# A change to a kernel

A Trainium2 kernel in raw Bass. Each change is traced through the code before it is run; then its result is given, and at the end why.

## The inputs

The reference program's inputs, by name, type and shape:

~~~text
L0_attn_x: float32 [4, 512, 128]
L0_attn_W_qkv: float32 [4, 128, 3072]
L0_attn_W_r: float32 [4, 128, 1024]
L0_attn_W_o: float32 [4, 1024, 128]
L0_attn_u: float32 [16, 64]
L0_attn_v: float32 [16, 64]
L0_attn_ln1_g: float32 [4, 128]
L0_attn_ln1_b: float32 [4, 128]
L0_attn_W_ff1: float32 [4, 128, 512]
L0_attn_b_ff1: float32 [4, 512]
L0_attn_W_ff2: float32 [4, 512, 128]
L0_attn_b_ff2: float32 [4, 128]
L0_attn_ln2_g: float32 [4, 128]
L0_attn_ln2_b: float32 [4, 128]
L0_ffn_gate_wi: float32 [128, 512]
L0_ffn_gate_bi: float32 [512]
L0_ffn_gate_wo: float32 [512, 128]
L0_ffn_gate_bo: float32 [128]
L0_ffn_exp_wi: float32 [8, 128, 512]
L0_ffn_exp_bi: float32 [8, 512]
L0_ffn_exp_wo: float32 [8, 512, 128]
L0_ffn_exp_bo: float32 [8, 128]
L0_c: float32 [4, 128]
L0_wmod: float32 [128, 768]
~~~

## The kernel

This version passes the check below. Parts that the changes do not touch are left out, as marked.

~~~python
import collections
from contextlib import ExitStack
import numpy as np
import concourse.bass as bass
from concourse import mybir
# ... lines 6 to 11 stand in the diff
P = 128
EPS = 1e-5
SELU_SCALE = 1.0507009873554805
SELU_ALPHA = 1.6732632423543772
def wait_alone(engine, signal, value):
    engine.wait_ge(signal, value)
    engine.nop(nofuse=True)
def places(fills, first_bank):
    on, found = [0, 0], {}
    for n, key in enumerate(fills):
        bank = (n + first_bank) % 2
        on[bank] += 1
# ... lines 24 to 30 stand in the diff
    DH = 64
# ... lines 32 to 38 stand in the diff
    QS = DH ** -0.5
    HEADS = 2 * PAIRS
    STEPS = PAIRS * KT
    LAST = PAIRS - 1
    QR = 32
# ... lines 44 to 55 left out
    FIRST, FIRST_ON = places([("kr", i) for i in range(L * PAIRS)] + [("c", 0), ("k", 0), ("q", 0), ("v", 0)], 0)
    BODY, BODY_ON = places([key for keys in FILLS_AT for key in keys], len(FIRST) % 2)
    END, END_ON = places([("h1", 0)] + [("f1", f) for f in range(FT)] + [("f2", 0), ("f2", 1)], 0)
    FILLS = len(BODY)
    ITEMS = L * B
# ... lines 61 to 67 stand in the diff
    with ctx:
        def sb(name, shape, dt=F32):
            return ctx.enter_context(nc.sbuf_tensor(name, shape, dt))
        def ps(name, banks=1):
            return ctx.enter_context(nc.psum_tensor(name, [P, banks * 512], F32))
        def sem(name):
            return ctx.enter_context(nc.semaphore(name))
        X = sb("X", [P, NT * D])
        H = sb("H", [P, (B + 1) * KT * D])
        HTC = sb("HTC", [P, S])
        MOD = sb("MOD", [P, B, 3 * D])
        CT = sb("CT", [P, B])
        CE = sb("CE", [P, B])
# ... lines 81 to 91 stand in the diff
        QL = sb("QL", [P, 2, S], F32R)
        KH = sb("KH", [P, 2, S], F32R)
        KL = sb("KL", [P, 2, S], F32R)
        KR = sb("KR", [P, 2, S])
        KS = sb("KS", [P, S])
        QF = sb("QF", [P, S])
        ONE = sb("ONE", [P, P], F32R)
        CRP = sb("CRP", [P, 2, S], F32R)
        WC = sb("WC", [P, L, HEADS])
        VV = sb("VV", [P, 4, KT, P])
        PR = sb("PR", [P, 4, 2, S])
        TR = sb("TR", [P, 2, KT, 2 * KT, KT, QR])
        PT = sb("PT", [P, 2, KT, 2, KT, P])
        VEC = sb("VEC", [P, 2, S])
        F = sb("F", [P, FT, S])
        Y = sb("Y", [P, KT, D])
        Z = sb("Z", [P, KT, D])
        YT = sb("YT", [P, S])
        ST = sb("ST", [P, NT, 6])
        MV = sb("MV", [P, NT, 2])
        VE = sb("VE", [P, NT])
        RS = sb("RS", [P, NT])
        HALF = sb("HALF", [P, NT])
        MIN = sb("MIN", [P, 4, 2])
        SUM = sb("SUM", [P, 4, 2])
        RC = sb("RC", [P, 4, 2])
        tr0 = TR[:, 0].rearrange("p a b c d -> p (a b c d)")
        tr1 = TR[:, 1].rearrange("p a b c d -> p (a b c d)")
        pt0 = PT[:, 0].rearrange("p a b c d -> p (a b c d)")
        pr = PR[:, :, :, :].rearrange("p a b c -> p (a b c)")
        WR = tr0.rearrange("p (l n) -> p l n", l=L)
        RT = tr1[:, 0:S]
        KRS = PT[:, :].rearrange("p s i h k n -> p (s i h k n)").rearrange("p (l a n) -> p l a n", l=2, a=PAIRS)
        UV = pr[:, 0:2 * HD].rearrange("p (a b) -> p a b", a=2)
# ... lines 126 to 153 stand in the diff
        FB = [SB[i // 2][:, i % 2 * 512:i % 2 * 512 + 512] for i in range(4)]
        ld_x, ld_c, ld_k, ld_moe, ld_ewo = (sem(n) for n in ("ld_x", "ld_c", "ld_k", "ld_moe", "ld_ewo"))
        ld_w = [sem(f"w{i}") for i in range(3)]
        ld_r = sem("ld_r")
        ld_kr = [sem(f"kr{i}") for i in range(2)]
        ld_o, ld_wo, ld_rt, ld_h = (sem(n) for n in ("ld_o", "ld_wo", "ld_rt", "ld_h"))
        ld_t = [sem(f"t{i}") for i in range(2)]
        ident_ok = sem("ident_ok")
        dve_ok = sem("dve_ok")
        var_ok, rstd_ok = sem("var_ok"), sem("rstd_ok")
        exp_c, cb_ok, mod_ok, mod_in = sem("exp_c"), sem("cb_ok"), sem("mod_ok"), sem("mod_in")
        norm_ok, tr_ok, tr_in = sem("norm_ok"), sem("tr_ok"), sem("tr_in")
        wc_ok, htc_ok, zero_ok = sem("wc_ok"), sem("htc_ok"), sem("zero_ok")
        ks_ok, kh_ok, k_ok, ql_ok = (sem(n) for n in ("ks_ok", "kh_ok", "k_ok", "ql_ok"))
        th_ok, c_out = sem("th_ok"), sem("c_out")
        kr_out = [sem(f"kr_out{i}") for i in range(2)]
        terms_d = nc.dram_tensor("key_terms", [L, PAIRS, 4, S], F32).ap()
        kr_d = nc.dram_tensor("keys_of_positions", [L, P, PAIRS, S], F32).ap()
        fill_ok = sem("fill_ok")
        bank_in = [sem(f"bank{i}_in") for i in range(2)]
        score_ok, min_ok, exp_ok, rec_ok, prob_ok = (sem(n) for n in ("score_ok", "min_ok", "exp_ok", "rec_ok", "prob_ok"))
        turn_ok = sem("turn_ok")
        mv_in = [[sem(f"mv{i}{half}_in") for half in "ab"] for i in range(2)]
# ... lines 177 to 184 stand in the diff
            return it * (FILLS // 2) + (FIRST_ON[k] + 1)
        def item_before(it):
            return ((it + (B - 1)) & (B - 1)) + (it < 1)
        def on_act_probs(n):
            return n % KT == 2
# ... lines 190 to 195 left out
        def _(sp):
            xt = x_d.rearrange("b (t p) d -> p (b t) d", p=P)
            ot = out_d.rearrange("b (t p) d -> p b t d", p=P)
            sp.dma_start(CT[:, :], c_d).then_inc(ld_c, 16)
            sp.dma_start(WM[:, :], wmod_d).then_inc(ld_c, 16)
            sp.dma_start(X[:, :].rearrange("p (t d) -> p t d", d=D), xt).then_inc(ld_x, 16)
# ... lines 202 to 259 left out
            def load_item(l, it, nl, before={}, after={}):
                steps = sp.snap(it * STEPS)
                pairs = sp.snap(it * PAIRS)
                for p in range(PAIRS):
                    if p in before:
                        before[p]()
                    if p == 5:
                        wait_alone(sp, fill_ok, fills_before(it) + BODY["h1", 0][0])
                        wait_alone(sp, h2_ok, it + 1)
                        sp.dma_start(Y[:, :, :].rearrange("p a b -> p (a b)"), H[:, bass.ts(sp.snap((it + 1) & (B - 1)), S)]).then_inc(ld_h, 16)
                    wait_alone(sp, turn_ok, steps + (p * KT + 2))
                    wait_alone(sp, pv_ok, pairs + (p + 1))
                    move(p - 1)
                    wait_alone(sp, score_ok, steps * 2 + (p + 1) * KT * 2)
# ... lines 274 to 290 stand in the diff
                next_o(l, it)
                with sp.Fori(1, B - 1) as b:
                    load_item(l, sp.snap(l * B + b), l)
                it = sp.snap(l * B + (B - 1))
                nl = sp.snap((l + 1) & (L - 1))
                load_item(l, it, nl, after={1: lambda: next_w(nl, it, 0), 4: lambda: next_w(nl, it, 1)})
                next_w(nl, it, 2)
            sp.wait_ge(turn_ok, ITEMS * STEPS + 2)
            sp.wait_ge(pv_ok, ITEMS * PAIRS + 1)
            move(LAST)
            sp.wait_ge(ld_kr[0], 16 * (2 + ITEMS * PAIRS // 2))
            sp.wait_ge(ld_kr[1], 16 * (1 + ITEMS * PAIRS // 2))
            for i in range(2):
# ... lines 304 to 319 stand in the diff
            pool.wait_ge(ident_ok, 1)
            nc.gpsimd.affine_select(out=ident[:, :], in_=ident[:, :], compare_op=ALU.not_equal, fill=1.0, base=0,
# ... lines 322 to 327 stand in the diff
            def rstd(n, tiles):
                pool.wait_ge(var_ok, n)
                nc.gpsimd.tensor_tensor(RS[:, 0:tiles], VE[:, 0:tiles], HALF[:, 0:tiles], ALU.pow).then_inc(rstd_ok, 1)
            def sum_k(p, pairs, loads, table, on_bank):
                _, k, m = table["k", p]
                wait_alone(pool, ld_kr[p % 2], loads + (p // 2 + 1) * 16)
                wait_alone(pool, bank_in[k], on_bank[k] + m)
                nc.gpsimd.tensor_tensor(KS[:, :], KS[:, :], KR[:, p % 2, :], ALU.add).then_inc(ks_ok, 1)
# ... lines 336 to 338 left out
            def low_k(p, pairs):
                wait_alone(pool, kh_ok, pairs + (p + 1))
                nc.gpsimd.tensor_tensor(KL[:, p % 2, :], KS[:, :], KH[:, p % 2, :].bitcast(F32), ALU.subtract).then_inc(k_ok, 1)
            def low_q(p, table, on_bank):
                _, k, m = table["q", p]
                wait_alone(pool, bank_in[k], on_bank[k] + m)
                nc.gpsimd.tensor_tensor(QL[:, p % 2, :], QF[:, :], QH[:, p % 2, :].bitcast(F32), ALU.subtract).then_inc(ql_ok, 1)
            def probs(n, steps):
                wait_alone(pool, rec_ok, steps + (n + 2))
                for h in range(2):
                    pr = PR[:, n % 4, h, :]
                    last = nc.gpsimd.tensor_scalar(pr, pr, RC[:, n % 4, h:h + 1], 1.0, ALU.mult, ALU.mult)
# ... lines 351 to 395 left out
                            affine(i, it, slot, params)
            probs(STEPS - 1, (ITEMS - 1) * STEPS)
            rstd(2 * L * B + 2, KT)
            for i in range(2):
                affine(i, ITEMS, B - 1, (L + 1) * (16 * LOADS_O))
# ... lines 401 to 407 stand in the diff
            nc.scalar.activation(CE[:, :], CT[:, :], ACT.Exp, scale=-1.0).then_inc(exp_c, 1)
            def take_fill(key, table, fills, pairs):
                kind, p = key
                n, k, _ = table[key]
                bank = PJ[k]
                act.wait_ge(fill_ok, fills + n)
                if kind == "k":
                    if table is BODY:
                        wait_alone(act, k_ok, pairs + p)
                    nc.scalar.mul(KS[:, :], bank[:, :], -QS).then_inc(bank_in[k], 1)
                elif kind == "q":
# ... lines 419 to 422 left out
                    nc.scalar.activation(QF[:, :], bank[:, :], ACT.Identity, bias=U[:, c:c + 1]).then_inc(bank_in[k], 1)
# ... lines 424 to 448 left out
            with act.Fori(0, ITEMS) as it:
# ... lines 450 to 452 left out
                for n in range(STEPS):
# ... lines 454 to 458 left out
                    for h in range(2):
                        nc.scalar.activation(PR[:, n % 4, h, :], SB[n % 2][:, h * 512:h * 512 + 512], ACT.Exp,
                                             bias=MIN[:, n % 4, h:h + 1], scale=-1.0, accum_out=SUM[:, n % 4, h:h + 1]
# ... lines 462 to 465 left out
                    if on_act_probs(n - 1):
                        act.wait_ge(rec_ok, steps + (n + 1))
                        for h in range(2):
                            pr = PR[:, (n - 1) % 4, h, :]
                            ins = nc.scalar.mul(pr, pr, RC[:, (n - 1) % 4, h:h + 1])
                        ins.then_inc(act_ok, 1)
            for p in range(PAIRS, PAIRS + 3):
                take_vec(p - 3, (ITEMS - 1) * PAIRS)
# ... lines 474 to 489 stand in the diff
            def norm_stats(src, tiles, link, n):
                for t in range(tiles):
                    last = v.bn_stats(ST[:, t, :], src[:, t * D:(t + 1) * D])
                link(last)
                for t in range(tiles):
                    last = v.bn_aggr(MV[:, t, :], ST[:, t, :])
                link(last)
                v.tensor_scalar(VE[:, 0:tiles], MV[:, 0:tiles, 1], EPS, None, ALU.add).then_inc(var_ok, 1)
                wait_alone(dve, rstd_ok, n)
            def normalise(dst, src, tiles, link):
                for t in range(tiles):
                    last = v.tensor_scalar(dst[:, t * D:(t + 1) * D], src[:, t * D:(t + 1) * D], MV[:, t, 0:1],
                                           RS[:, t:t + 1], ALU.subtract, ALU.mult)
                link(last)
            def row(ap):
                return ap.unsqueeze(1).to_broadcast([P, KT, D])
            def tk(ap):
                return ap.rearrange("p (t d) -> p t d", d=D)
            def chain(base):
                n = [0]
                def link(ins):
                    n[0] += 1
                    ins.then_inc(dve_ok, 1)
                    if isinstance(base, int):
                        dve.wait_ge(dve_ok, base + n[0])
                    else:
                        wait_alone(dve, dve_ok, base + n[0])
                return link, n
# ... lines 518 to 585 left out
            LINKS = 4
# ... lines 587 to 635 left out
            _, k, _ = FIRST["c", 0]
# ... lines 637 to 640 left out
            with dve.Fori(0, ITEMS) as it:
# ... lines 642 to 647 left out
                links = dve.snap(it * LINKS + before)
# ... lines 649 to 658 left out
                assert n1[0] == LINKS, n1
            reciprocals(STEPS - 1, (ITEMS - 1) * STEPS)
            for n in range(STEPS - 2, STEPS):
                turn(n, (ITEMS - 1) * (STEPS - PAIRS), (ITEMS - 1) * PAIRS, (ITEMS - 1) * (PAIRS // 2 * MOVED))
# ... lines 663 to 669 stand in the diff
            end = (ITEMS + 1) * LINKS + before + B - 1
            def bank_total(table, key):
                return on_bank_before(table[key][1], ITEMS) + table[key][2]
            for n in (0, 1, 2, 3, 4, 7, 5, 6, 8):
                finish(n, ITEMS, B - 1, link, END, fills_before(ITEMS))
# ... lines 675 to 758 stand in the diff
            def mod_rows(n):
                for b in range(B):
                    i = n * B + b
                    if i >= 2:
                        pe.wait_ge(mod_in, i - 1)
                    mm(PJ[b % 2][:, 0:3 * D], CB[:, b, :], WM[:, n * 3 * D:(n + 1) * 3 * D], start=True, stop=True
                       ).then_inc(mod_ok, 1)
            def transposes(bank, src):
                for t in range(KT):
                    last = nc.tensor.transpose(bank[:, t * P:(t + 1) * P], src[:, t * P:(t + 1) * P], ident[:, :])
# ... lines 769 to 772 left out
            def part(key, table, fills, on_bank):
                kind, p = key
                n, k, m = table[key]
                bank = PJ[k]
                pe.wait_ge(bank_in[k], on_bank[k] + (m - 1))
                if kind in ("q", "k"):
                    c = (0 if kind == "q" else HD) + p % PAIRS * P
                    ins = mm(bank[:, :], WQKV[:, c:c + P], HTC[:, :], start=True, stop=True)
                elif kind == "v":
                    c = 2 * HD + p % PAIRS * P
                    for q in range(KT):
                        ins = mm(bank[:, q * P:(q + 1) * P], HTC[:, q * P:(q + 1) * P], WQKV[:, c:c + P],
                                 start=True, stop=True)
                elif kind == "kr":
                    l, p = divmod(p, PAIRS)
                    ins = mm(bank[:, :], WR[:, l, p * P:(p + 1) * P], RT[:, :], start=True, stop=True)
# ... lines 789 to 898 left out
            pe.wait_ge(ld_o, (L + 1) * 16 * LOADS_O)
            for key in END:
                if key[0] == "h1":
                    pe.wait_ge(h1_ok, ITEMS + 1)
                if key == ("f1", 0):
                    _, j, c = END["h1", 0]
                    pe.wait_ge(bank_in[j], on_bank[j] + c)
                part(key, END, fills_before(ITEMS), on_bank)
            for k in range(2):
                pe.wait_ge(bank_in[k], on_bank_before(k, ITEMS) + END_ON[k])
            mod_rows(1)
            for b in range(B):
                pe.wait_ge(norm_ok, B + b + 1)
                if b >= 2:
# ... lines 913 to 945 stand in the diff
    a = {k: np.asarray(x) for k, x in inputs.items()}
    B, S, D = a["L0_attn_x"].shape
    L = a["L0_attn_W_qkv"].shape[0]
    FT = a["L0_attn_b_ff1"].shape[1] // P
    E = a["L0_ffn_exp_bi"].shape[0]
# ... lines 951 to 953 left out
    enc = np.concatenate([np.sin(ang), np.cos(ang)], axis=-1).astype(np.float32)
    g = lambda n: a["L0_" + n]
    arrays = [
        g("attn_x"), g("attn_W_qkv"), g("attn_W_r"), g("attn_W_o"),
        g("attn_u").reshape(-1, P).T, np.stack([g("attn_u").reshape(-1), g("attn_v").reshape(-1)]),
# ... lines 959 to 965 stand in the diff
    sent, args = {}, []
    for i, x in enumerate(arrays):
        x = np.ascontiguousarray(x)
        sent[f"in_{i}"] = x
        args.append(nc.dram_tensor(f"in_{i}", x.shape, mybir.dt.from_np(x.dtype), kind="ExternalInput").ap())
# ... lines 971 to 974 left out
~~~

## The check

Each version is built for the chip and then run in the instruction-level simulator with its race detector on. The run must end, and the outputs must be finite and agree with the reference within bounds. A version can fail by a data race, a semaphore race, a deadlock, NaN or inf, wrong values, a read of memory that it has not written, or a refusal by the build. The simulator fills memory that was never written with NaN and refuses most reads of bytes that still belong to an earlier tile. The race detector takes semaphore waits and drains, with what follows from them, as order. Queue order serves between TensorE's matmuls and transposes, except in the row-tile case below; on another engine it does not order a compute instruction's write after an earlier compute instruction's read, whatever the distance. It also counts as data races, when nothing orders them, two engines on one PSUM bank and 32-partition quadrant, reads included; two matmuls from different row tiles of one tiling mode into one bank and quadrant; and two Pool instructions in which different Q7 cores both read or both write the same 16 partitions, the cores being counted from each operand's start partition. A wait on an engine's compute instruction covers its earlier compute instructions. Most reads of SBUF or PSUM bytes last written under another tensor's name are refused, padding included.

## Change 1, to the kernel above

~~~diff
--- before.py
+++ after.py
@@ -6,6 +6,7 @@
 F32 = mybir.dt.float32
 F32R = mybir.dt.float32r
 U32 = mybir.dt.uint32
+I32 = mybir.dt.int32
 ALU = mybir.AluOpType
 ACT = mybir.ActivationFunctionType
 AX_X = mybir.AxisListType.X
@@ -24,7 +25,7 @@
         found[key] = (n + 1, bank, on[bank])
     return found, on
 def adaln_block(nc, x_d, wqkv_d, wr_d, wo_d, u_d, uv_d, ln1g_d, ln1b_d, wf1_d, bf1_d, wf2_d, bf2_d, ln2g_d, ln2b_d,
-                gwi_d, gbi_d, gwo_d, gbo_d, ewi_d, ebi_d, ewo_d, ebo_d, c_d, wmod_d, rt_d, out_d):
+                gwi_d, gbi_d, gwo_d, gbo_d, ew_d, ewo_d, c_d, wmod_d, rt_d, out_d):
     B, S, D = x_d.shape
     L, _, QKV = wqkv_d.shape
     HD = QKV // 3
@@ -32,7 +33,7 @@
     PAIRS = HD // P
     DF = wf1_d.shape[2]
     FT = DF // P
-    E = ewi_d.shape[0]
+    E, _, WW = ew_d.shape
     KT = S // P
     NT = B * KT
     STEPS = PAIRS * 2 * KT
@@ -61,7 +62,13 @@
     assert FILLS % 2 == 0 and len(FIRST) % 2 == 0 and PAIRS % 2 == 0
     assert B & (B - 1) == 0 and L & (L - 1) == 0 and FT == 4
     LOG_B = B.bit_length() - 1
-    UNITS = E + 1
+    GT = 2 * P
+    CAPACITY = NT * P
+    GROUPS = (2 * NT * P - E) // GT + E
+    RW = 2 * D + 4
+    NOWHERE = 2.0 ** 17
+    THRESHOLDS = CAPACITY // GT
+    CLEARED = (E * CAPACITY + 2 * GT) // ITEMS * RW // P
     LNP = 5
     LOADS_O = 8
     ctx = ExitStack()
@@ -81,11 +88,12 @@
         CB = sb("CB", [P, B, P])
         WM = sb("WM", [P, 6 * D])
         WQKV = sb("WQKV", [P, QKV])
-        WO = sb("WO", [P, PAIRS, D])
-        WF1 = sb("WF1", [P, DF])
-        WF2 = sb("WF2", [P, FT, D])
+        WP = sb("WP", [P, PAIRS * D + DF + FT * D + LNP * D])
+        WO = WP[:, 0:PAIRS * D].rearrange("p (a d) -> p a d", d=D)
+        WF1 = WP[:, PAIRS * D:PAIRS * D + DF]
+        WF2 = WP[:, PAIRS * D + DF:PAIRS * D + DF + FT * D].rearrange("p (a d) -> p a d", d=D)
+        LN = WP[:, PAIRS * D + DF + FT * D:].rearrange("p (n d) -> p n d", d=D)
         BF1 = sb("BF1", [P, FT])
-        LN = sb("LN", [P, LNP, D])
         U = sb("U", [P, PAIRS])
         ident = sb("ident", [P, P])
         QH = sb("QH", [P, 2, S], F32R)
@@ -126,28 +134,47 @@
         WRV = pr[:, 2 * HD:3 * HD]
         TERM_HIGH, TERM_LOW = (F[0:L * HEADS, n, :].bitcast(F32R) for n in range(2))
         EWO = tr0.rearrange("p (e f d) -> p e f d", e=E, f=FT)
-        EWI = pr.rearrange("p (e f) -> p e f", e=E)
+        WT = pr[:, 0:4 * WW].rearrange("p (s c) -> p s c", s=4)
         HID = PT[:, 1].rearrange("p a b c d -> p (a b c d)").rearrange("p (s f n) -> p s f n", s=2, f=FT)
         HT = pt0[:, 0:B * S]
         EX = pt0[:, B * S:B * S + FT * S].rearrange("p (f n) -> p f n", f=FT)
         RL = F
-        ACC = Z
+        ROW = [at[:, 0:2 * KT * RW].rearrange("p (t k c) -> p t k c", t=KT, k=2) for at in (WQKV, WP)]
+        GR = WQKV[:, 0:8 * RW].rearrange("p (s h c) -> p s h c", s=4, h=2)
+        HIDG = HID.rearrange("p s f n -> p s (f n)")[:, :, 0:FT * GT].rearrange("p s (f n) -> p s f n", f=FT)
+        XT = YT[:, :].rearrange("p (s n) -> p s n", s=2)
+        OUTR = Z[:, :, :].rearrange("p (s h) d -> p s h d", s=2)
         GWI = tr1[:, 0:DF]
         GWO = tr1[:, DF:DF + FT * D].rearrange("p (f d) -> p f d", f=FT)
         at = DF + FT * D
-        EBO = tr1[:, at:at + E * D].rearrange("p (e d) -> p e d", e=E)
-        at += E * D
         GBO = tr1[:, at:at + D]
         GBI = tr1[:, at + D:at + D + FT]
         at += D + FT
-        EBI = tr1[:, at:at + E * FT].rearrange("p (e f) -> p e f", e=E)
+        def small(*shape):
+            nonlocal at
+            n = int(np.prod(shape))
+            flat = tr1[:, at:at + n]
+            at += n
+            names = "abcd"[:len(shape)]
+            return flat.rearrange(f"p ({' '.join(names)}) -> p {' '.join(names)}", **dict(zip(names, shape)))
+        BEFORE, ONES = small(P), small(P)
+        HIT, SEEN, MARK = small(2, KT * 2, E), small(2, 2 * KT + 1, E), small(KT * 2, E)
+        RANK, SPOT, SPOTU = small(KT, E), small(KT * 2), small(B, KT * 2).bitcast(U32)
+        BASE, FIRST_BASE, COUNT, ENDS = small(E), small(E), small(E), small(E)
+        STEP, EDGE, UPTO, WORK = small(THRESHOLDS), small(E, THRESHOLDS), small(E, E), small(E, E)
+        NTH, PLACE = small(GROUPS), small(2)
+        PAST, PICK = small(GROUPS, E), small(GROUPS, E)
+        WHO, SINCE, LEFT, FROM = small(GROUPS), small(GROUPS), small(GROUPS), small(GROUPS)
+        REAL, SPARE = small(GROUPS, 2), small(GROUPS, 2)
+        KEEP, TRASH, DEST = (small(GROUPS, 2).bitcast(U32) for n in range(3))
+        TABLE = small(2, GROUPS).bitcast(I32)
+        assert at <= 8 * KT * P
         TOP = sb("TOP", [P, KT, 8])
         TIX = sb("TIX", [P, KT, 8], U32)
         TIF = sb("TIF", [P, KT, 8])
-        W12 = sb("W12", [P, KT, 2, E])
         WS = sb("WS", [P, KT, 2])
-        WG = sb("WG", [P, KT, E])
         IOTA = sb("IOTA", [P, E])
+        ZERO = sb("ZERO", [P, CLEARED // 5])
         SB = [ps(f"SB{i}", 2) for i in range(2)]
         PVB, OAC = ps("PVB"), ps("OAC")
         PJ = [ps(f"PJ{i}") for i in range(2)]
@@ -177,8 +204,15 @@
         act_ok = sem("act_ok")
         pv_ok, vec_in, o_ok, o_in = (sem(n) for n in ("pv_ok", "vec_in", "o_ok", "o_in"))
         yn_ok, ys_ok, h1_ok, zn_ok, zs_ok, h2_ok = (sem(n) for n in ("yn_ok", "ys_ok", "h1_ok", "zn_ok", "zs_ok", "h2_ok"))
-        e1_ok, ee_ok, er_ok, et_ok, eh_ok, e2_ok, ey_ok, fin_ok, st_out = (
-            sem(n) for n in ("e1_ok", "ee_ok", "er_ok", "et_ok", "eh_ok", "e2_ok", "ey_ok", "fin_ok", "st_out"))
+        e1_ok, ee_ok, er_ok, et_ok, eh_ok, e2_ok, ey_ok, st_out = (
+            sem(n) for n in ("e1_ok", "ee_ok", "er_ok", "et_ok", "eh_ok", "e2_ok", "ey_ok", "st_out"))
+        x_ok, const_ok, pj_in, seen_ok, rk_ok, rk_in, row_ok, mark_ok, spot_ok = (
+            sem(n) for n in ("x_ok", "const_ok", "pj_in", "seen_ok", "rk_ok", "rk_in", "row_ok", "mark_ok", "spot_ok"))
+        table_ok, xt_ok, sum_out, x_out, clear_out = (sem(n) for n in ("table_ok", "xt_ok", "sum_out", "x_out", "clear_out"))
+        rows_out = [sem(f"rows{i}_out") for i in range(2)]
+        ld_g = [sem(f"g{i}") for i in range(4)]
+        rows_d = nc.dram_tensor("expert_rows", [E * CAPACITY + 2 * GT, RW], F32).ap()
+        sums_d = nc.dram_tensor("sums", [NT * P + GT, D], F32).ap()
         def fills_before(it):
             return it * FILLS + len(FIRST)
         def on_bank_before(k, it):
@@ -274,17 +308,25 @@
                     load_terms(l if p + 2 < PAIRS else nl, (p + 2) % PAIRS)
                     wait_alone(sp, ks_ok, pairs + (p + 2))
                     load_kr(l if p + 3 < PAIRS else nl, (p + 3) % PAIRS)
+                    if p == 5:
+                        clear(it)
                     if p in after:
                         after[p]()
             def next_w(l, it, i):
                 wait_alone(sp, fill_ok, fills_before(it) + (i and BODY["v", (4, LAST)[i - 1]][0]))
                 load_w(l, i)
+            def clear(it):
+                n = (E * CAPACITY + 2 * GT) // ITEMS
+                sp.dma_start(rows_d[bass.ds(sp.snap(it * n), n), :].rearrange("r c -> (r c)").rearrange("(p n) -> p n", p=P
+                                                                                                        ).rearrange("p (a n) -> p a n", a=5),
+                             ZERO[:, :].unsqueeze(1).to_broadcast([P, 5, CLEARED // 5])).then_inc(clear_out, 16)
             def next_wo(l, it):
                 wait_alone(sp, o_ok, it + 1)
                 load_wo(l)
             def next_o(l, it):
                 wait_alone(sp, h2_ok, it + 2)
                 load_o(l)
+            sp.wait_ge(ident_ok, 4)
             with sp.Fori(0, L) as l:
                 it = sp.snap(l * B)
                 load_item(l, it, l, {2: lambda: next_wo(l, it)})
@@ -304,16 +346,28 @@
                 sp.wait_ge(ld_t[i], 16 * (1 + ITEMS * PAIRS // 2))
             sp.wait_ge(o_ok, ITEMS + 1)
             for dst, src in ((GWI, gwi_d), (GWO, gwo_d.rearrange("(a p) d -> p a d", p=P)), (GBI, gbi_d),
-                             (EBI, ebi_d), (GBO, gbo_d.partition_broadcast(P)),
-                             (EBO, ebo_d.rearrange("e d -> (e d)").partition_broadcast(P).rearrange("p (e d) -> p e d", e=E))):
+                             (GBO, gbo_d.partition_broadcast(P))):
                 sp.dma_start(dst, src).then_inc(ld_moe, 16)
-            sp.dma_start(EWI, ewi_d.rearrange("e p f -> p e f")).then_inc(ld_ewo, 16)
             for e in range(E):
                 sp.dma_start(EWO[:, e], ewo_d[e].rearrange("(a p) d -> p a d", p=P)).then_inc(ld_ewo, 16)
-            for g in range(B):
-                sp.wait_ge(fin_ok, g + 1)
-                sp.dma_start(ot[:, g], X[:, g * S:(g + 1) * S].rearrange("p (t d) -> p t d", d=D)).then_inc(st_out, 16)
-            sp.wait_ge(st_out, 16 * B)
+            sp.wait_ge(clear_out, 16 * ITEMS)
+            sp.wait_ge(x_ok, B)
+            sp.dma_start(sums_d[NT * P:, :].rearrange("(h p) d -> p h d", p=P), ZERO[:, 0:2 * D].rearrange("p (h d) -> p h d", h=2)).then_inc(x_out, 16)
+            sp.dma_start(sums_d[0:NT * P, :].rearrange("(t p) d -> p t d", p=P), X[:, :].rearrange("p (t d) -> p t d", d=D)
+                         ).then_inc(x_out, 16)
+            sp.wait_ge(table_ok, 1)
+            for i in range(2):
+                sp.wait_ge(rows_out[i], 16 * 2 * KT * (B // 2))
+            for i in range(GROUPS):
+                if i >= 4:
+                    sp.wait_ge(ey_ok, i - 3)
+                e = sp.value_load(TABLE[0:1, 0, i:i + 1], min_val=0, max_val=E - 1)
+                sp.dma_start(WT[:, i % 4, :], ew_d[bass.ds(e, 1)].rearrange("o p c -> p (o c)")).then_inc(ld_g[i % 4], 16)
+                at = sp.value_load(TABLE[0:1, 1, i:i + 1], min_val=0, max_val=E * CAPACITY)
+                sp.dma_start(GR[:, i % 4], rows_d[bass.ds(at, GT), :].rearrange("(h p) c -> p h c", p=P)).then_inc(ld_g[i % 4], 16)
+            sp.wait_ge(sum_out, 32 * GROUPS)
+            sp.dma_start(out_d.rearrange("b s d -> (b s) d"), sums_d[0:NT * P, :]).then_inc(st_out, 16)
+            sp.wait_ge(st_out, 16)
         @block.gpsimd
         def _(pool):
             nc.gpsimd.memset(ident[:, :], 0.0).then_inc(ident_ok, 1)
@@ -322,6 +376,7 @@
                                     pattern=[[-1, P]], channel_multiplier=1).then_inc(ident_ok, 1)
             nc.gpsimd.iota(IOTA[:, :], [[1, E]], base=0, channel_multiplier=0,
                            allow_small_or_imprecise_dtypes=True).then_inc(ident_ok, 1)
+            nc.gpsimd.memset(ZERO[:, :], 0.0)
             nc.gpsimd.memset(HALF[:, :], -0.5).then_inc(ident_ok, 1)
             nc.gpsimd.memset(tr1[:, S:], 0.0)
             pool.wait_ge(ident_ok, 4)
@@ -401,7 +456,51 @@
             rstd(2 * L * B + 3, KT)
             for i in range(2, 4):
                 affine(i, ITEMS, B - 1, (L + 1) * (16 * LOADS_O))
+            pool.wait_ge(o_ok, ITEMS + 1)
+            nc.gpsimd.memset(ONES, 1.0).then_inc(const_ok, 1)
+            pool.wait_ge(const_ok, 1)
+            nc.gpsimd.affine_select(out=BEFORE, in_=ONES, compare_op=ALU.is_gt, fill=0.0, base=0,
+                                    pattern=[[1, P]], channel_multiplier=-1).then_inc(const_ok, 1)
+            nc.gpsimd.iota(NTH, [[1, GROUPS]], base=0, channel_multiplier=0, allow_small_or_imprecise_dtypes=True)
+            nc.gpsimd.iota(PLACE, [[P, 2]], base=0, channel_multiplier=1, allow_small_or_imprecise_dtypes=True).then_inc(const_ok, 1)
             rstd(2 * L * B + 4, NT)
+            for i in range(3):
+                pool.wait_ge(ld_w[i], 16 * (L + 1))
+            def copies(b):
+                pool.wait_ge(norm_ok, B + b + 1)
+                if b >= 2:
+                    pool.wait_ge(rows_out[b % 2], 16 * 2 * KT)
+                h = H[:, b * S:(b + 1) * S].rearrange("p (t d) -> p t d", d=D)
+                nc.gpsimd.memset(ROW[b % 2][:, :, :, 2 * D + 1:], 0.0)
+                for k in range(2):
+                    nc.gpsimd.tensor_copy(ROW[b % 2][:, :, k, 0:D], h)
+                nc.gpsimd.iota(ROW[b % 2][:, :, :, 2 * D].bitcast(U32), [[P, KT], [0, 2]], base=b * S, channel_multiplier=1
+                               ).then_inc(mark_ok, 1)
+            for b in range(2):
+                copies(b)
+            for b in range(B):
+                pool.wait_ge(mark_ok, b + 1)
+                pool.wait_ge(row_ok, b + 1)
+                pool.wait_ge(spot_ok, b + 1)
+                for t in range(KT):
+                    for k in range(2):
+                        i = t * 2 + k
+                        pool.indirect_dma_start(
+                            out=rows_d, out_offset=bass.IndirectOffsetOnAxis(ap=SPOTU[:, b, i:i + 1], axis=0),
+                            in_=ROW[b % 2][:, t, k, :], in_offset=None, bounds_check=E * CAPACITY - 1, oob_is_err=False
+                        ).then_inc(rows_out[b % 2], 16)
+                if b + 2 < B:
+                    copies(b + 2)
+            pool.wait_ge(x_out, 32)
+            for i in range(GROUPS):
+                pool.wait_ge(ey_ok, i + 1)
+                if i >= 1:
+                    pool.wait_ge(sum_out, 32 * i)
+                for h in range(2):
+                    pool.indirect_dma_start(
+                        out=sums_d, out_offset=bass.IndirectOffsetOnAxis(ap=DEST[:, i, h:h + 1], axis=0),
+                        in_=OUTR[:, i % 2, h, :], in_offset=None, bounds_check=NT * P + GT - 1, oob_is_err=True,
+                        compute_op=ALU.add).then_inc(sum_out, 16)
         @block.scalar
         def _(act):
             act.wait_ge(ld_c, 32)
@@ -474,16 +573,24 @@
             for key in END:
                 if on_act(key):
                     take_fill(key, END, fills_before(ITEMS), 0)
-            act.wait_ge(ld_moe, 16 * 6)
-            with act.Fori(0, B) as g:
-                tiles = act.snap(g * (UNITS * FT))
-                for j in range(UNITS * FT):
-                    u, f = divmod(j, FT)
-                    bias = GBI[:, f:f + 1] if u == 0 else EBI[:, u - 1, f:f + 1]
-                    act.wait_ge(e1_ok, tiles + (j + 1))
-                    act.wait_ge(eh_ok, tiles + (j + 1))
-                    nc.scalar.activation(EX[:, j % 4, :], FB[j % 4][:, :], ACT.Exp, bias=bias).then_inc(ee_ok, 1)
-                    nc.scalar.activation(RL[:, j % 4, :], FB[j % 4][:, :], ACT.Relu, bias=bias).then_inc(er_ok, 1)
+            act.wait_ge(ld_moe, 16 * 4)
+            for j in range(B * FT):
+                f = j % FT
+                act.wait_ge(e1_ok, j + 1)
+                act.wait_ge(eh_ok, j + 1)
+                nc.scalar.activation(EX[:, j % 4, :], FB[j % 4], ACT.Exp, bias=GBI[:, f:f + 1]).then_inc(ee_ok, 1)
+                nc.scalar.activation(RL[:, j % 4, :], FB[j % 4], ACT.Relu, bias=GBI[:, f:f + 1]).then_inc(er_ok, 1)
+            for i in range(GROUPS):
+                for half in range(2):
+                    j = B * FT + 2 * i + half
+                    act.wait_ge(e1_ok, j + 1)
+                    act.wait_ge(eh_ok, j + 1)
+                    for kind, out, signal in ((ACT.Exp, EX, ee_ok), (ACT.Relu, RL, er_ok)):
+                        for c in range(2):
+                            cols = slice(c * GT, (c + 1) * GT)
+                            ins = nc.scalar.activation(out[:, j % 4, cols], FB[j % 4][:, cols], kind,
+                                                       bias=WT[:, i % 4, DF + 2 * half + c:DF + 2 * half + c + 1])
+                        ins.then_inc(signal, 1)
         @block.vector
         def _(dve):
             v = nc.vector
@@ -663,7 +770,7 @@
             def add_branch(b):
                 x, branch = tk(X[:, b * S:(b + 1) * S]), tk(H[:, b * S:(b + 1) * S])
                 link(v.tensor_tensor(branch, branch, row(MOD[:, b, 2 * D:3 * D]), ALU.mult))
-                return v.tensor_tensor(x, x, branch, ALU.add)
+                v.tensor_tensor(x, x, branch, ALU.add).then_inc(x_ok, 1)
             link, n1 = chain(ITEMS * LINKS + before)
             for b in range(B - 1):
                 add_branch(b)
@@ -675,84 +782,148 @@
             wait_alone(dve, h2_ok, ITEMS + 2)
             link, n2 = chain(end)
             dve.wait_ge(dve_ok, end)
-            link(add_branch(B - 1))
+            add_branch(B - 1)
+            dve.wait_ge(x_ok, B)
             take_mod(1)
             modulated(2 * L * B + 4, link)
             take_transposed()
             dve.wait_ge(tr_in, B)
             signed_gate(link)
-            before2 = end + n2[0]
-            dve.wait_ge(ld_moe, 16 * 6)
+            dve.wait_ge(ld_moe, 16 * 4)
             dve.wait_ge(ident_ok, 4)
-            for signal, n in ((er_ok, 4), (eh_ok, 4), (ey_ok, 1)):
+            dve.wait_ge(const_ok, 3)
+            for signal, n in ((er_ok, 4), (eh_ok, 4)):
                 dve.sem_inc(signal, n)
-            TILES = UNITS * FT
-            y, acc = Y[:, :, :], ACC[:, :, :]
-            GLINKS = 8 + UNITS - 1
-            with dve.Fori(0, B) as g:
-                tiles = dve.snap(g * TILES)
-                links = dve.snap(g * GLINKS + before2)
-                link, n3 = chain(links)
-                def capped(j):
-                    dve.wait_ge(ee_ok, tiles + (j + 1))
-                    e = EX[:, j % 4, :]
-                    v.tensor_scalar(e, e, 1.0, -1.0, ALU.min, ALU.add).then_inc(et_ok, 1)
-                def selu(j):
-                    u, f = divmod(j, FT)
-                    if u >= 2 and f == 0:
-                        dve.wait_ge(e2_ok, g * UNITS + (u - 1))
-                    wait_alone(dve, et_ok, tiles + (j + 1))
-                    dve.wait_ge(er_ok, tiles + (j + 5))
-                    v.scalar_tensor_tensor(out=HID[:, u % 2, f, :], in0=EX[:, j % 4, :], scalar=SELU_ALPHA,
-                                           in1=RL[:, j % 4, :], op0=ALU.mult, op1=ALU.add).then_inc(eh_ok, 1)
-                def top2():
-                    for t in range(KT):
-                        last = v.max(TOP[:, t, :], Y[:, t, :])
-                    link(last)
-                    for t in range(KT):
-                        last = v.max_index(TIX[:, t, :], TOP[:, t, :], Y[:, t, :])
-                    link(last)
-                    v.tensor_copy(TIF[:, :, :], TIX[:, :, :])
-                    link(v.tensor_tensor(WS[:, :, 0:1], TOP[:, :, 0:1], TOP[:, :, 1:2], ALU.add))
-                    link(v.reciprocal(WS[:, :, 1:2], WS[:, :, 0:1]))
-                    link(v.tensor_tensor(TOP[:, :, 0:2], TOP[:, :, 0:2], WS[:, :, 1:2].to_broadcast([P, KT, 2]), ALU.mult))
-                    for t in range(KT):
-                        for k in range(2):
-                            last = v.tensor_scalar(W12[:, t, k, :], IOTA[:, :], TIF[:, t, k:k + 1], TOP[:, t, k:k + 1],
-                                                   ALU.is_equal, ALU.mult)
-                    link(last)
-                    link(v.tensor_tensor(WG[:, :, :], W12[:, :, 0, :], W12[:, :, 1, :], ALU.add))
-                def take_out(u):
-                    dve.wait_ge(e2_ok, g * UNITS + (u + 1))
-                    bias = GBO[:, :] if u == 0 else EBO[:, u - 1, :]
-                    ins = v.scalar_tensor_tensor(out=y, in0=tk(PJ[u % 2][:, :]), scalar=SELU_SCALE, in1=row(bias),
-                                                 op0=ALU.mult, op1=ALU.add)
-                    ins.then_inc(ey_ok, 1)
-                    wait_alone(dve, ey_ok, g * UNITS + (u + 2))
-                    if u == 0:
-                        top2()
-                        return
-                    for t in range(KT):
-                        w = WG[:, t, u - 1:u]
-                        if u == 1:
-                            last = v.tensor_scalar(ACC[:, t, :], Y[:, t, :], w, None, ALU.mult)
-                        else:
-                            last = v.scalar_tensor_tensor(out=ACC[:, t, :], in0=Y[:, t, :], scalar=w,
-                                                          in1=ACC[:, t, :], op0=ALU.mult, op1=ALU.add)
-                    link(last)
-                for j in range(TILES):
+            v.tensor_scalar(STEP, IOTA[:, 0:THRESHOLDS], float(GT), None, ALU.mult)
+            v.tensor_scalar(FIRST_BASE, IOTA[:, :], float(CAPACITY), -NOWHERE, ALU.mult, ALU.add)
+            v.tensor_scalar(BASE, IOTA[:, :], float(CAPACITY), -NOWHERE, ALU.mult, ALU.add)
+            v.memset(SEEN.rearrange("p a b c -> p (a b c)"), 0.0)
+            link(v.tensor_tensor(UPTO, IOTA[:, :].unsqueeze(2).to_broadcast([P, E, E]),
+                                 IOTA[:, :].unsqueeze(1).to_broadcast([P, E, E]), ALU.is_ge))
+            y = Y[:, :, :]
+            def capped(j):
+                dve.wait_ge(ee_ok, j + 1)
+                e = EX[:, j % 4, :]
+                v.tensor_scalar(e, e, 1.0, -1.0, ALU.min, ALU.add).then_inc(et_ok, 1)
+            def selu(j, hidden):
+                wait_alone(dve, et_ok, j + 1)
+                dve.wait_ge(er_ok, j + 5)
+                v.scalar_tensor_tensor(out=hidden, in0=EX[:, j % 4, :], scalar=SELU_ALPHA,
+                                       in1=RL[:, j % 4, :], op0=ALU.mult, op1=ALU.add).then_inc(eh_ok, 1)
+            def gate_tiles(b):
+                for f in range(FT):
+                    j = b * FT + f
                     capped(j)
-                    if j >= 1:
-                        selu(j - 1)
-                    if j % FT == FT - 1 and j >= 2 * FT - 1:
-                        take_out(j // FT - 1)
-                selu(TILES - 1)
-                take_out(UNITS - 1)
-                gate = MOD[:, :, :].rearrange("p b d -> p (b d)")[:, bass.ts(g * 3 + 2, D)]
-                link(v.tensor_tensor(acc, acc, gate.unsqueeze(1).to_broadcast([P, KT, D]), ALU.mult))
-                x = X[:, bass.ts(g, S)]
-                v.tensor_tensor(x, x, ACC[:, :, :].rearrange("p a b -> p (a b)"), ALU.add).then_inc(fin_ok, 1)
-                assert n3[0] == GLINKS, n3
+                    if f >= 1:
+                        selu(j - 1, HID[:, b % 2, f - 1, :])
+                if b >= 2:
+                    dve.wait_ge(e2_ok, b - 1)
+                selu(b * FT + FT - 1, HID[:, b % 2, FT - 1, :])
+            def best_two(b):
+                dve.wait_ge(e2_ok, b + 1)
+                v.scalar_tensor_tensor(out=y, in0=tk(PJ[b % 2][:, :]), scalar=SELU_SCALE, in1=row(GBO),
+                                       op0=ALU.mult, op1=ALU.add).then_inc(pj_in, 1)
+                wait_alone(dve, pj_in, b + 1)
+                for t in range(KT):
+                    last = v.max(TOP[:, t, :], Y[:, t, :])
+                link(last)
+                for t in range(KT):
+                    last = v.max_index(TIX[:, t, :], TOP[:, t, :], Y[:, t, :])
+                link(last)
+                link(v.tensor_copy(TIF[:, :, :], TIX[:, :, :]))
+                hit = HIT[:, b % 2].rearrange("p (t k) e -> p t k e", k=2)
+                for k in range(2):
+                    last = v.tensor_tensor(hit[:, :, k, :], TIF[:, :, k:k + 1].to_broadcast([P, KT, E]),
+                                           IOTA[:, :].unsqueeze(1).to_broadcast([P, KT, E]), ALU.is_equal)
+                link(last)
+                v.tensor_tensor(SEEN[:, b % 2, KT:2 * KT, :], hit[:, :, 0, :], hit[:, :, 1, :], ALU.add).then_inc(seen_ok, 1)
+                link(v.tensor_tensor(WS[:, :, 0:1], TOP[:, :, 0:1], TOP[:, :, 1:2], ALU.add))
+                link(v.reciprocal(WS[:, :, 1:2], WS[:, :, 0:1]))
+                link(v.tensor_tensor(TOP[:, :, 0:2], TOP[:, :, 0:2], WS[:, :, 1:2].to_broadcast([P, KT, 2]), ALU.mult))
+                dve.wait_ge(mark_ok, b + 1)
+                for k in range(2):
+                    last = v.tensor_tensor(ROW[b % 2][:, :, k, D:2 * D], row(MOD[:, b, 2 * D:3 * D]),
+                                           TOP[:, :, k:k + 1].to_broadcast([P, KT, D]), ALU.mult)
+                last.then_inc(row_ok, 1)
+            def positions(b):
+                ranks = (PVB, OAC)[b % 2]
+                dve.wait_ge(rk_ok, b + 1)
+                link(v.tensor_tensor(RANK, ranks[:, 0:KT * E].rearrange("p (t e) -> p t e", e=E),
+                                     BASE.unsqueeze(1).to_broadcast([P, KT, E]), ALU.add))
+                v.tensor_tensor(BASE, BASE, ranks[:, KT * E:(KT + 1) * E], ALU.add).then_inc(rk_in, 1)
+                mark, hit = (at.rearrange("p (t k) e -> p t k e", k=2) for at in (MARK, HIT[:, b % 2]))
+                for k in range(2):
+                    last = v.tensor_tensor(mark[:, :, k, :], hit[:, :, k, :], RANK, ALU.mult)
+                link(last)
+                link(v.tensor_reduce(SPOT, MARK, AX_X, ALU.add))
+                v.tensor_scalar(SPOTU[:, b, :], SPOT, NOWHERE, None, ALU.add).then_inc(spot_ok, 1)
+            for b in range(B):
+                gate_tiles(b)
+                if b >= 1:
+                    best_two(b - 1)
+                if b >= 2:
+                    positions(b - 2)
+            positions(B - 2)
+            best_two(B - 1)
+            positions(B - 1)
+            dve.wait_ge(rk_in, B)
+            link(v.tensor_tensor(COUNT, BASE, FIRST_BASE, ALU.subtract))
+            link(v.tensor_tensor(EDGE, COUNT.unsqueeze(2).to_broadcast([P, E, THRESHOLDS]),
+                                 STEP.unsqueeze(1).to_broadcast([P, E, THRESHOLDS]), ALU.is_gt))
+            link(v.tensor_reduce(ENDS, EDGE, AX_X, ALU.add))
+            link(v.tensor_tensor(WORK, UPTO, ENDS.unsqueeze(1).to_broadcast([P, E, E]), ALU.mult))
+            link(v.tensor_reduce(ENDS, WORK, AX_X, ALU.add))
+            link(v.tensor_tensor(PAST, NTH.unsqueeze(2).to_broadcast([P, GROUPS, E]),
+                                 ENDS.unsqueeze(1).to_broadcast([P, GROUPS, E]), ALU.is_ge))
+            v.tensor_reduce(WHO, PAST, AX_X, ALU.add)
+            link(v.tensor_tensor(PICK, PAST, ENDS.unsqueeze(1).to_broadcast([P, GROUPS, E]), ALU.mult))
+            link(v.tensor_reduce(SINCE, PICK, AX_X, ALU.max))
+            link(v.tensor_tensor(SINCE, NTH, SINCE, ALU.subtract))
+            link(v.tensor_scalar(SINCE, SINCE, float(GT), None, ALU.mult))
+            v.tensor_scalar(TABLE[:, 0, :], WHO, float(E - 1), None, ALU.min)
+            v.tensor_tensor(PICK, IOTA[:, :].unsqueeze(1).to_broadcast([P, GROUPS, E]),
+                            WHO.unsqueeze(2).to_broadcast([P, GROUPS, E]), ALU.is_equal)
+            link(v.scalar_tensor_tensor(out=FROM, in0=WHO, scalar=float(CAPACITY), in1=SINCE, op0=ALU.mult, op1=ALU.add))
+            v.tensor_scalar(TABLE[:, 1, :], FROM, float(E * CAPACITY), None, ALU.min).then_inc(table_ok, 1)
+            link(v.tensor_tensor(PICK, PICK, COUNT.unsqueeze(1).to_broadcast([P, GROUPS, E]), ALU.mult))
+            link(v.tensor_reduce(LEFT, PICK, AX_X, ALU.add))
+            link(v.tensor_tensor(LEFT, LEFT, SINCE, ALU.subtract))
+            link(v.tensor_tensor(REAL, LEFT.unsqueeze(2).to_broadcast([P, GROUPS, 2]),
+                                 PLACE.unsqueeze(1).to_broadcast([P, GROUPS, 2]), ALU.is_gt))
+            v.tensor_scalar(KEEP, REAL, float(2 * CAPACITY - 1), None, ALU.mult)
+            link(v.tensor_scalar(SPARE, REAL, -1.0, 1.0, ALU.mult, ALU.add))
+            link(v.tensor_scalar(PLACE, PLACE, float(NT * P), None, ALU.add))
+            link(v.tensor_tensor(TRASH, SPARE, PLACE.unsqueeze(1).to_broadcast([P, GROUPS, 2]), ALU.mult))
+            def rows_turned(i):
+                dve.wait_ge(tr_ok, 1 + B + i + 1)
+                v.tensor_copy(XT[:, i % 2, :], (PVB, OAC)[i % 2][:, 0:GT]).then_inc(xt_ok, 1)
+            def group_tiles(i):
+                for half in range(2):
+                    capped(B * FT + 2 * i + half)
+                dve.wait_ge(e2_ok, B + max(i - 1, 0))
+                for half in range(2):
+                    selu(B * FT + 2 * i + half, HIDG[:, i % 2, 2 * half:2 * half + 2, :].rearrange("p f n -> p (f n)"))
+            def products(i):
+                out = OUTR[:, i % 2]
+                if i >= 2:
+                    dve.wait_ge(sum_out, 32 * (i - 1))
+                dve.wait_ge(e2_ok, B + i + 1)
+                bias = WT[:, i % 4, DF + FT:]
+                v.scalar_tensor_tensor(out=out, in0=PJ[i % 2][:, 0:GT].rearrange("p (h d) -> p h d", d=D), scalar=SELU_SCALE,
+                                       in1=bias.unsqueeze(1).to_broadcast([P, 2, D]), op0=ALU.mult, op1=ALU.add).then_inc(pj_in, 1)
+                link(v.tensor_tensor(DEST[:, i, :], GR[:, i % 4, :, 2 * D].bitcast(U32), KEEP[:, i, :], ALU.bitwise_and))
+                v.tensor_tensor(DEST[:, i, :], DEST[:, i, :], TRASH[:, i, :], ALU.bitwise_or)
+                wait_alone(dve, pj_in, B + i + 1)
+                v.tensor_tensor(out, out, GR[:, i % 4, :, D:2 * D], ALU.mult).then_inc(ey_ok, 1)
+            rows_turned(0)
+            rows_turned(1)
+            group_tiles(0)
+            for i in range(GROUPS):
+                if i + 2 < GROUPS:
+                    rows_turned(i + 2)
+                if i + 1 < GROUPS:
+                    group_tiles(i + 1)
+                products(i)
         @block.tensor
         def _(pe):
             mm = nc.tensor.matmul
@@ -913,33 +1084,82 @@
                     pe.wait_ge(tr_in, b - 1)
                 transposes((PVB, OAC)[b % 2], H[:, b * S:(b + 1) * S]).then_inc(tr_ok, 1)
             pe.wait_ge(tr_in, B)
-            pe.wait_ge(ld_moe, 16 * 6)
-            TILES = UNITS * FT
-            with pe.Fori(0, B) as g:
-                tiles = pe.snap(g * TILES)
-                def hidden(u):
-                    if u == 1:
-                        pe.wait_ge(ld_ewo, 16 * (E + 1))
+            pe.wait_ge(ld_moe, 16 * 4)
+            pe.wait_ge(const_ok, 3)
+            def gate_hidden(b):
+                for f in range(FT):
+                    j = b * FT + f
+                    pe.wait_ge(er_ok, j + 1)
+                    mm(FB[j % 4], GWI[:, f * P:(f + 1) * P], HT[:, b * S:(b + 1) * S], start=True, stop=True).then_inc(e1_ok, 1)
+            def gate_second(b):
+                pe.wait_ge(eh_ok, (b + 1) * FT + 4)
+                if b >= 2:
+                    pe.wait_ge(pj_in, b - 1)
+                for q in range(KT):
                     for f in range(FT):
-                        j = u * FT + f
-                        pe.wait_ge(er_ok, tiles + (j + 1))
-                        w = GWI[:, f * P:(f + 1) * P] if u == 0 else EWI[:, u - 1, f * P:(f + 1) * P]
-                        mm(FB[j % 4][:, :], w, HT[:, bass.ts(g, S)], start=True, stop=True).then_inc(e1_ok, 1)
-                def second(u):
-                    pe.wait_ge(eh_ok, tiles + ((u + 1) * FT + 4))
-                    if u != 1:
-                        pe.wait_ge(ey_ok, g * UNITS + max(u, 1))
-                    for q in range(KT):
-                        for f in range(FT):
-                            w = GWO[:, f, :] if u == 0 else EWO[:, u - 1, f, :]
-                            last = mm(PJ[u % 2][:, q * P:(q + 1) * P], HID[:, u % 2, f, q * P:(q + 1) * P], w,
-                                      start=(f == 0), stop=(f == FT - 1))
-                    last.then_inc(e2_ok, 1)
-                hidden(0)
-                for u in range(UNITS):
-                    if u + 1 < UNITS:
-                        hidden(u + 1)
-                    second(u)
+                        last = mm(PJ[b % 2][:, q * P:(q + 1) * P], HID[:, b % 2, f, q * P:(q + 1) * P], GWO[:, f, :],
+                                  start=(f == 0), stop=(f == FT - 1))
+                last.then_inc(e2_ok, 1)
+            def ranks(b):
+                bank = (PVB, OAC)[b % 2]
+                pe.wait_ge(seen_ok, b + 1)
+                if b >= 2:
+                    pe.wait_ge(rk_in, b - 1)
+                seen = SEEN[:, b % 2].rearrange("p t e -> p (t e)")
+                for back in range(KT + 1):
+                    at = (KT - back) * E
+                    last = mm(bank[:, 0:(KT + 1) * E], BEFORE if back == 0 else ONES, seen[:, at:at + (KT + 1) * E],
+                              start=(back == 0), stop=(back == KT))
+                last.then_inc(rk_ok, 1)
+            gate_hidden(0)
+            for b in range(B):
+                if b + 1 < B:
+                    gate_hidden(b + 1)
+                gate_second(b)
+                if b >= 1:
+                    ranks(b - 1)
+            ranks(B - 1)
+            def turned(i):
+                bank = (PVB, OAC)[i % 2]
+                pe.wait_ge(ld_g[i % 4], (i // 4 + 1) * 32)
+                if i < 2:
+                    pe.wait_ge(rk_in, B - 1 + i)
+                else:
+                    pe.wait_ge(xt_ok, i - 1)
+                for h in range(2):
+                    last = nc.tensor.transpose(bank[:, h * P:(h + 1) * P], GR[:, i % 4, h, 0:D], ident[:, :])
+                last.then_inc(tr_ok, 1)
+            def hidden(i):
+                pe.wait_ge(xt_ok, i + 1)
+                for f in range(FT):
+                    j = B * FT + 2 * i + f // 2
+                    if f % 2 == 0:
+                        pe.wait_ge(er_ok, j + 1)
+                    ins = mm(FB[j % 4][:, f % 2 * GT:(f % 2 + 1) * GT], WT[:, i % 4, f * P:(f + 1) * P],
+                             XT[:, i % 2, :], start=True, stop=True)
+                    if f % 2:
+                        ins.then_inc(e1_ok, 1)
+            def second(i):
+                e = pe.value_load(TABLE[0:1, 0, i:i + 1], min_val=0, max_val=E - 1)
+                pe.wait_ge(eh_ok, B * FT + 2 * (i + 1) + 4)
+                pe.wait_ge(pj_in, B + i - 1)
+                weights = EWO.rearrange("p e f d -> p (e f d)")
+                for h in range(2):
+                    for f in range(FT):
+                        last = mm(PJ[i % 2][:, h * P:(h + 1) * P], HIDG[:, i % 2, f, h * P:(h + 1) * P],
+                                  weights[:, bass.ds(e * FT * D + f * D, D)], start=(f == 0), stop=(f == FT - 1))
+                last.then_inc(e2_ok, 1)
+            pe.wait_ge(table_ok, 1)
+            pe.wait_ge(ld_ewo, 16 * E)
+            turned(0)
+            turned(1)
+            hidden(0)
+            for i in range(GROUPS):
+                if i + 2 < GROUPS:
+                    turned(i + 2)
+                if i + 1 < GROUPS:
+                    hidden(i + 1)
+                second(i)
 def kernel(**inputs):
     import concourse.bacc as _bacc
     from concourse.bass_utils import run_bass_kernel_spmd as _run
@@ -959,7 +1179,8 @@
         g("attn_ln1_g"), g("attn_ln1_b"), g("attn_W_ff1"), g("attn_b_ff1").reshape(L, FT, P).transpose(0, 2, 1),
         g("attn_W_ff2"), g("attn_b_ff2"), g("attn_ln2_g"), g("attn_ln2_b"),
         g("ffn_gate_wi"), g("ffn_gate_bi").reshape(FT, P).T, g("ffn_gate_wo"), g("ffn_gate_bo"),
-        g("ffn_exp_wi"), g("ffn_exp_bi").reshape(E, FT, P).transpose(2, 0, 1), g("ffn_exp_wo"), g("ffn_exp_bo"),
+        np.concatenate([g("ffn_exp_wi"), g("ffn_exp_bi").reshape(E, FT, P).transpose(0, 2, 1),
+                        np.broadcast_to(g("ffn_exp_bo")[:, None, :], (E, P, D))], axis=2), g("ffn_exp_wo"),
         g("c").T, g("wmod"), enc.T,
     ]
     nc = _bacc.Bacc("TRN2", target_bir_lowering=False, num_devices=1)
~~~

### Trace

1. Hunks in order.
- Names: I32; `ew_d` replaces four expert inputs.
- Constants: GT=256, CAPACITY=NT*P, GROUPS, RW=2D+4, THRESHOLDS, CLEARED.
- WP merges WO, WF1, WF2 and LN.
- Aliases: WT on PR; ROW on WQKV and WP; GR on WQKV; HIDG on PT; XT on YT; OUTR on Z; many small tables on tr1.
- ZERO is new; W12 and WG go.
- New semaphores, and DRAM tensors `rows_d` and `sums_d`.
- SP: `clear(it)` per item, a new tail with gathers, and one final output DMA.
- Pool: ZERO memset, constants, row copies, scatters, accumulating scatters.
- ACT, DVE and PE: gate tiles, ranks, group table, then GROUPS groups of 256 rows.
- Host: one packed expert array.

2. Sizes. `HT` and `EX` share pt0 (4096 floats with KT=4), which bounds B at 4; EWO in tr0 bounds E at 8. Take B=4, E=8, D=128. CAPACITY=2048 and GROUPS=4088//256+8=23. In tr1 the cursor runs 1156 after GBI, 1412 after ONES, 1748 after MARK, 2052 after WORK, 2445 after PICK, and about 2813 at the end, under 4096. WT needs 4*644=2576 of 4096. ROW and GR need 2080 floats; with PAIRS=8, WQKV has 3072 and WP 2688. ZERO adds 1.7 KiB for 16 items; a rough SBUF sum is about 196 KB, so several KiB remain. CLEARED: 16896/16*260/128=2145=5*429, exact.

3. Are the ranks right? SEEN has zero slots 0..3, data 4..7, zero slot 8. For output t, `back=0` multiplies BEFORE by slot 4+t, and `back=k` multiplies ONES by slot 4+t-k. Column 4 collects all four tiles. BEFORE keeps ones where m-p>0, so it counts earlier partitions. One start and one stop on the same columns form a sound group. BASE then adds e*CAPACITY-2^17, exact in fp32, and SPOTU removes the offset. Correct.

4. Is the table right? EDGE counts thresholds below COUNT, a ceiling by 256; UPTO makes it cumulative. The worst sum is 23. An unused group gets WHO=8, row 16384, LEFT<=0 and REAL=0, so DEST is 2048+p+128h. A real row gives id & 4095. The gather at 16384 ends inside 16896. IDs within one expert are distinct, and trash rows are distinct, so no DMA into `sums_d` repeats an index.

5. Gate trips. er_ok and eh_ok start at 4, so PE's j=0 passes. DVE trip 2 reaches `best_two(1)` and `positions(0)`; PE has issued `ranks(0)` in its trip 1 after seen_ok 1. Pool's scatter 0 needs spot_ok 1, then `copies(2)` raises mark_ok to 3, which `best_two(2)` needs on trip 3. At the end, `positions(2)` precedes `best_two(3)`. HIT and SEEN slot reuse follows `positions(b-2)`, whose rk_ok wait covers PE's reads. No cycle.

6. Group trips. `turned(0)` waits rk_in 3 for PVB and `turned(1)` waits 4 for OAC. `second(0)` waits pj_in 3, releasing PJ0, and `second(1)` waits 4. SP load 4 waits ey_ok 1, and PE reaches `turned(4)` in trip 2 before `second(2)`, while products(0) needs only second(0). XT slot 0 for group 2 waits tr_ok of `turned(2)`, issued after `hidden(0)`, so the matmul reads are covered. HIDG for group 2 waits e2_ok B+1. The last trip, 22, has no later turn and closes with products(22). The base 1 in `1 + B + i + 1` depends on omitted code and cannot be checked here.

7. Accumulation. Pool waits ey_ok i+1 and sum_out 32*i, so each group's pair lands before the next pair issues. OUTR reuse at i=2 waits sum_out 32, which only group 0's two DMAs can supply. The initial X copy and zero trash rows are held by `pool.wait_ge(x_out, 32)`. Products read GR before `ey_ok`, and SP refills only after it.

8. Old readers of WQKV and WP: Pool waits all three ld_w at 16*(L+1) and norm_ok, which follows h2_ok and the last feed-forward. DVE writes ROW only after mark_ok. `copies(2)` waits rows_out[0] at 128, the full eight scatters. These aliases are ordered by the printed waits, apart from the omitted load counts.

9. Who orders the two writers of `rows_d`? The first is SP: `dma_start(rows_d[bass.ds(...)...], ZERO...).then_inc(clear_out, 16)`, once in every item. The second is Pool: `indirect_dma_start(out=rows_d, ...)` after mark_ok, row_ok and spot_ok. clear_out is new, so no omitted unchanged line can wait on it. Its only printed wait is `sp.wait_ge(clear_out, 16 * ITEMS)` on SP.

10. Does SP pass that order on before Pool scatters? The ld_moe and ld_ewo DMAs are issued before the clear_out wait. After it SP waits x_ok and issues the two x_out DMAs. Pool's `pool.wait_ge(x_out, 32)` stands after the whole `for b in range(B)` scatter loop. mark_ok comes from Pool; row_ok and spot_ok come from DVE, whose chain holds ld_moe, ident_ok, const_ok, PE and ACT signals, none following the clear_out wait.

11. Could the later ld_moe completion stand in? The Trainium skill's DMA page says a semaphore write is strongly ordered behind earlier writes on its own SDMA engine, but also that completion is not FIFO per issuing engine, and that the ordering an author has is the completion semaphore. GBI and other loads give no explicit order for the clear. By the check's rule, which counts waits and what follows from them, the pair stays open. Elapsed time between an item and the scatter is not an order.

12. Do the bytes overlap? The clears cover all 16896 rows, 1056 per item. With B=4, SPOTU values reach every expert region used, so each scattered row lies in some item's cleared range. A late clear would also erase a routed row. The gathers themselves are ordered behind both writers on SP, so only write against write is exposed.

13. Other new DRAM traffic: the final copy waits sum_out 32*23. ZERO's memset precedes the HALF memset whose ident_ok 4 SP awaits before any clear. Both close.

14. Weighing: arithmetic, capacity and handshakes hold, and the one open pair is clear DMA against scatter DMA on `rows_d`. It is unordered on every schedule, though simulated values would probably be right because the clears finish early. The forecast is a DRAM data race, with doubt over whether the detector credits queue order between DMAs.

Verdict before the run: it fails with a data race (chance of passing: 42 in 100).

### Result

The version passed the check.

## Why change 1 passed

A near version failed with a data race:

~~~text
RaceCondition: Single-core race (core 0)
READ(sums) without proper synchronization with prior op WRITE(sums) that updates sum_out to 16, but this READ only waited on sum_out >= 0. Both are SDMA packets (numbered per (queue, engine) ring, over the whole run, in the order their producers registered them): prior is packet #32 on SWDGE queue 0 (qPoolDynamic) engine 0; current is packet #33 on SWDGE queue 0 (qPoolDynamic) engine 0: same ring (engine 0), but no packet from #32 up to (not including) #33 carries DMB, and a bit on the later packet itself orders nothing before it. Remedy: DMB on the earlier packet (or one between them) if the  [cut]
[cut]
~~~

From that version to this one:

~~~diff
--- before.py
+++ after.py
@@ -213,5 +213,5 @@
         ld_g = [sem(f"g{i}") for i in range(4)]
         rows_d = nc.dram_tensor("expert_rows", [E * CAPACITY + 2 * GT, RW], F32).ap()
-        sums_d = nc.dram_tensor("sums", [NT * P + P, D], F32).ap()
+        sums_d = nc.dram_tensor("sums", [NT * P + GT, D], F32).ap()
         def fills_before(it):
             return it * FILLS + len(FIRST)
@@ -353,5 +353,5 @@
             sp.wait_ge(clear_out, 16 * ITEMS)
             sp.wait_ge(x_ok, B)
-            sp.dma_start(sums_d[NT * P:, :], ZERO[:, 0:D]).then_inc(x_out, 16)
+            sp.dma_start(sums_d[NT * P:, :].rearrange("(h p) d -> p h d", p=P), ZERO[:, 0:2 * D].rearrange("p (h d) -> p h d", h=2)).then_inc(x_out, 16)
             sp.dma_start(sums_d[0:NT * P, :].rearrange("(t p) d -> p t d", p=P), X[:, :].rearrange("p (t d) -> p t d", d=D)
                          ).then_inc(x_out, 16)
@@ -500,5 +500,5 @@
                     pool.indirect_dma_start(
                         out=sums_d, out_offset=bass.IndirectOffsetOnAxis(ap=DEST[:, i, h:h + 1], axis=0),
-                        in_=OUTR[:, i % 2, h, :], in_offset=None, bounds_check=NT * P + P - 1, oob_is_err=True,
+                        in_=OUTR[:, i % 2, h, :], in_offset=None, bounds_check=NT * P + GT - 1, oob_is_err=True,
                         compute_op=ALU.add).then_inc(sum_out, 16)
         @block.scalar
@@ -893,6 +893,6 @@
             v.tensor_scalar(KEEP, REAL, float(2 * CAPACITY - 1), None, ALU.mult)
             link(v.tensor_scalar(SPARE, REAL, -1.0, 1.0, ALU.mult, ALU.add))
-            link(v.tensor_scalar(LEFT, PLACE[:, 0:1].to_broadcast([P, GROUPS]), float(NT * P), None, ALU.add))
-            link(v.tensor_tensor(TRASH, SPARE, LEFT.unsqueeze(2).to_broadcast([P, GROUPS, 2]), ALU.mult))
+            link(v.tensor_scalar(PLACE, PLACE, float(NT * P), None, ALU.add))
+            link(v.tensor_tensor(TRASH, SPARE, PLACE.unsqueeze(1).to_broadcast([P, GROUPS, 2]), ALU.mult))
             def rows_turned(i):
                 dve.wait_ge(tr_ok, 1 + B + i + 1)
~~~

The easiest place to break is the pair of accumulating scatters in one group. Pool waits `sum_out, 32 * i` only before the pair, so the `h=0` and `h=1` DMAs may overlap, and each reads `sums` and then writes it. They must name different rows.

Real rows differ: one expert holds each token at most once. Padding rows differ because `TRASH` multiplies `SPARE` by the two-wide `PLACE`. With the trace's sizes that gives 2048+p and 2176+p. `sums_d`, its zeroing and `bounds_check` all have `GT` spare rows.

The near version built `TRASH` from `PLACE[:, 0:1]`, so both halves used row 2048+p. The message fits: a READ of `sums` against the prior WRITE that takes `sum_out` to 16, waiting only for 0. That is likely the first pair. Same ring gives no order between that earlier write and the later read; the Trainium skill's DMA page agrees.

The clears of `rows_d` are likely ordered by `dve.wait_ge(ld_moe, 16 * 4)`. The clears and the later `GWI` load each have 128 partitions outermost, so by that page each uses all 16 engines, and each engine's semaphore write lands after its earlier writes. `spot_ok` carries this to Pool. No run isolates this order.

On a chip. No chip run of this version is shown, and a pass in the simulator leaves that open.

The trace in hindsight. Step 11 went wrong. It cited the strongly ordered semaphore write, then dismissed it through "completion is not FIFO per issuing engine". That caveat concerns a later DMA on fewer engines, such as k = 1 behind k = 16. The engine counts were never worked out. The clear's `"(p n) -> p n", p=P` and the 128-partition `GWI` load both give k = 16, and DVE waits for the full 64. The facts in step 10 hold, but they leave the pair open only if ld_moe gives no order, and ld_moe is issued after every clear even though it precedes the clear_out wait. Step 14 inherits the error of step 11, and its "unordered on every schedule" is unsupported. The passing version shows no such race in the simulator.

Step 4 checked distinct rows only inside one DMA, although its 2048+p+128h already separates the pair. Step 7 wrote that the "pair lands before the next pair issues" and never asked what orders the two members. The printed `for h in range(2)` with no wait inside raises that question, and `PLACE` answers it.

Step 1 miscounted: `ew_d` replaces three expert inputs, `ewi_d`, `ebi_d` and `ebo_d`, while `ewo_d` stays.

To carry over. When two accumulating indirect DMAs are issued with no wait between them, check that their row sets are disjoint, padding rows included. Before calling an earlier DMA unordered, count the engines of both it and any later DMA on the same queue whose full completion is waited on.
